# A change to a kernel

A Trainium2 kernel in Tile. Each change is traced through the code before it is run; then its result is given, and at the end why.

## The inputs

From the reference program:

~~~python
kernel_name = 'mk_adj_resnorm_d1_adj_256_054488'
def setup_inputs(seed: int = 0):
    np.random.seed(seed)
    _w = jnp.asarray
    def _rec_inputs():
        import jax
        import jax.numpy as jnp
        _gk = jax.random.key(seed)
        x = -7.109e-05 + 0.9999 * jax.random.normal(jax.random.fold_in(_gk, 1), (8, 2048, 256), jnp.float32)
        _a = jax.random.bernoulli(jax.random.fold_in(_gk, 2), 0.00390625, (2048, 2048))
        _a = jnp.logical_or(_a, jnp.swapaxes(_a, -1, -2))
        _a = jnp.logical_or(_a, jnp.eye(2048, dtype=bool))
        adj = _a.astype(jnp.int32)
        return x, adj
    x, adj = _rec_inputs()
    def _L0_gnn_setup():
        import jax, jax.numpy as jnp
        import numpy as np
        EPS = 1e-05
        def _layernorm(x, g, b):
            mu = jnp.mean(x, axis=-1, keepdims=True)
            var = jnp.mean(jnp.square(x - mu), axis=-1, keepdims=True)
            return (x - mu) * jax.lax.rsqrt(var + EPS) * g + b
        key = jax.random.key(seed)
        ks = jax.random.split(key, 8)
        F, N, C, H = (4096, 64, 256, 8)
        x = jax.random.normal(ks[0], (F, N, C), dtype=jnp.float32)
        adj = jax.random.randint(ks[1], (N, N), 0, 2, dtype=jnp.int32)
        adj = jnp.maximum(adj, jnp.eye(N, dtype=jnp.int32))
        s = 1.0 / np.sqrt(C)
        w_qkv = jax.random.normal(ks[2], (C, 3 * C), dtype=jnp.float32) * s
        w1 = jax.random.normal(ks[3], (C, C), dtype=jnp.float32) * s
        b1 = jnp.zeros((C,), dtype=jnp.float32)
        w2 = jax.random.normal(ks[4], (C, C), dtype=jnp.float32) * s
        b2 = jnp.zeros((C,), dtype=jnp.float32)
        ln1_g = jnp.ones((C,), jnp.float32)
        ln1_b = jnp.zeros((C,), jnp.float32)
        ln2_g = jnp.ones((C,), jnp.float32)
        ln2_b = jnp.zeros((C,), jnp.float32)
        return {'x': x, 'adj': adj, 'w_qkv': w_qkv, 'ln1_g': ln1_g, 'ln1_b': ln1_b, 'ln2_g': ln2_g, 'ln2_b': ln2_b, 'w1': w1, 'b1': b1, 'w2': w2, 'b2': b2}
    _L0_gnn_all = _L0_gnn_setup()
    _L0_gnn_in = {k: v for k, v in _L0_gnn_all.items() if k in ('w_qkv', 'ln1_g', 'ln1_b', 'ln2_g', 'ln2_b', 'w1', 'b1', 'w2', 'b2', )}
    del _L0_gnn_all
    return {
        "x": x,
        "adj": adj,
        "L0_gnn_w_qkv": _L0_gnn_in["w_qkv"],
        "L0_gnn_ln1_g": _L0_gnn_in["ln1_g"],
        "L0_gnn_ln1_b": _L0_gnn_in["ln1_b"],
        "L0_gnn_ln2_g": _L0_gnn_in["ln2_g"],
        "L0_gnn_ln2_b": _L0_gnn_in["ln2_b"],
        "L0_gnn_w1": _L0_gnn_in["w1"],
        "L0_gnn_b1": _L0_gnn_in["b1"],
        "L0_gnn_w2": _L0_gnn_in["w2"],
        "L0_gnn_b2": _L0_gnn_in["b2"],
    }
~~~

## The kernel

This version passes the check below.

~~~python
import math
from collections import deque
from contextlib import ExitStack
import concourse.bass as bass
import concourse.tile as tile
from concourse import mybir
from concourse._compat import with_exitstack
from concourse.masks import make_identity
F32 = mybir.dt.float32
BF16 = mybir.dt.bfloat16
I32 = mybir.dt.int32
F8 = mybir.dt.float8e5
AF = mybir.ActivationFunctionType
ALU = mybir.AluOpType
AX = mybir.AxisListType
P = 128
H = 8
D = 32
CH = 512
EPS = 1e-5
SUM_MIN = 1e-25
SUM_MAX = 1e19
BANK, TURNED = -1, -2
MASKED = -57344.0
BIG = 2.0 ** 64
LOWEST = -3.0e38
def stats(nc, small, t, mhalf):
    st = small.tile([P, nc.vector.BN_STATS_DIM], F32, name="st")
    nc.vector.bn_stats(st, t)
    mv = small.tile([P, nc.vector.BN_AGGR_DIM], F32, name="mv")
    nc.vector.bn_aggr(mv, st)
    rs = small.tile([P, 1], F32, name="rs")
    nc.gpsimd.tensor_scalar(rs, mv[:, 1:2], EPS, 1.0, op0=ALU.add, op1=ALU.mult)
    nc.gpsimd.tensor_tensor(rs, rs, mhalf, ALU.pow)
    return mv, rs
def normalize(nc, dst, t, mv, rs):
    nc.vector.tensor_scalar(dst, t, mv[:, 0:1], rs, op0=ALU.subtract, op1=ALU.mult)
@with_exitstack
def fast_path(ctx, tc, cst, x, adj, out, RS):
    nc = tc.nc
    F, N, C = x.shape
    NCK, TPC, MB = N // CH, CH // P, N // P
    dp = ctx.enter_context(tc.tile_pool(name="dp", bufs=1, space=bass.MemoryType.DRAM))
    mkp = ctx.enter_context(tc.tile_pool(name="mkp", bufs=2))
    ld = ctx.enter_context(tc.tile_pool(name="ld", bufs=3))
    kp = ctx.enter_context(tc.tile_pool(name="kp", bufs=2 * NCK + 2))
    qp = ctx.enter_context(tc.tile_pool(name="qp", bufs=NCK + 1))
    vp = ctx.enter_context(tc.tile_pool(name="vp", bufs=2 * NCK + 2))
    pp = ctx.enter_context(tc.tile_pool(name="pp", bufs=10))
    work = ctx.enter_context(tc.tile_pool(name="work", bufs=1))
    yp = ctx.enter_context(tc.tile_pool(name="yp", bufs=2))
    op = ctx.enter_context(tc.tile_pool(name="op", bufs=1))
    small = ctx.enter_context(tc.tile_pool(name="small", bufs=4))
    ps_s = [ctx.enter_context(tc.tile_pool(name=f"ps_s{i}", bufs=1, space=bass.MemoryType.PSUM)) for i in range(3)]
    ps_x = [ctx.enter_context(tc.tile_pool(name=f"ps_x{i}", bufs=1, space=bass.MemoryType.PSUM)) for i in range(2)]
    ctx.enter_context(tc.manual_schedule())
    ident, identb, wqkv, w1s, w2s = cst["ident"], cst["identb"], cst["wqkv"], cst["w1s"], cst["w2s"]
    state = {"pair": 0, "side": None, "turn": 0, "turned": False}
    def score_pair():
        i = state["pair"]
        state["pair"] = (i + 1) % 3
        return ps_s[i].tile([P, 2, CH], F32, name=f"s{i}")
    def bank(dt=F32):
        shape = [P, CH] if dt == F32 else [P, 2, CH]
        if state["side"] is not None:
            i = 1 - state["side"]
            return ps_x[i].tile(shape, dt, name=f"x{i}")
        i = state["turn"]
        state["turn"] = (i + 1) % 5
        pool = ps_s[i] if i < 3 else ps_x[i - 3]
        return pool.tile(shape, dt, name=f"s{i}" if i < 3 else f"x{i - 3}")
    MD = dp.tile([NCK, P, MB, CH], F8, name="md")
    MK = {}
    def turn_mask(qc, mc):
        if mc == 0:
            MK[0, qc] = mkp.tile([P, MB, CH], F8, name="mask")
        cv = ld.tile([P, TPC, CH], BF16, name="in")
        for half in range(2):
            t = ld.tile([P, 2, CH], I32, name="in")
            q0 = qc * CH + half * 2 * P
            nc.sync.dma_start(t, adj[q0:q0 + 2 * P, mc * CH:(mc + 1) * CH].rearrange("(j p) m -> p j m", p=P))
            nc.vector.tensor_scalar(cv[:, 2 * half:2 * half + 2, :], t, 0.0, MASKED, op0=ALU.is_le, op1=ALU.mult)
            yield 1
        yield 1
        for half in range(2):
            yield BANK
            ps = bank(BF16)
            for r in range(2):
                for j in range(TPC):
                    rr = 2 * half + r
                    nc.tensor.transpose(ps[:, r, j * P:(j + 1) * P], cv[:, j, rr * P:(rr + 1) * P], identb)
            nc.scalar.copy(MK[0, qc][:, mc * TPC + 2 * half:mc * TPC + 2 * half + 2, :], ps, saturate=False)
        if mc == NCK - 1:
            nc.sync.dma_start(MD[qc], MK[0, qc])
    def load_mask(f, qc):
        MK[f, qc] = mkp.tile([P, MB, CH], F8, name="mask")
        nc.sync.dma_start(MK[f, qc], MD[qc])
    QT, KT, V = {}, {}, {}
    def project(f, c):
        xc = ld.tile([P, TPC, C], F32, name="in")
        nc.sync.dma_start(xc, x[f, c * CH:(c + 1) * CH, :].rearrange("(j p) c -> p j c", p=P))
        yield 3
        yield TURNED
        state["turned"] = True
        xT = work.tile([P, 2, CH], F32, name="turned")
        for a in range(2):
            yield BANK
            ps = bank()
            for j in range(TPC):
                nc.tensor.transpose(ps[:, j * P:(j + 1) * P], xc[:, j, a * P:(a + 1) * P], ident)
            nc.scalar.copy(xT[:, a, :], ps)
        yield 1
        for store, pool, name, k0 in ((KT, kp, "kT", C), (QT, qp, "qT", 0)):
            if store is QT:
                QT[f, c] = pool.tile([P, 2, CH], F32, name=name)
            for g in range(2):
                if store is KT:
                    KT[f, c, g] = pool.tile([P, CH], F32, name=name)
                yield BANK
                ps = bank()
                for a in range(2):
                    nc.tensor.matmul(ps, wqkv[:, a, k0 + g * P:k0 + (g + 1) * P], xT[:, a, :],
                                     start=(a == 0), stop=(a == 1))
                nc.scalar.copy(KT[f, c, g] if store is KT else QT[f, c][:, g, :], ps)
        for g in range(2):
            yield BANK
            v = vp.tile([P, TPC, P], F32, name="v")
            ps = bank()
            for j in range(TPC):
                for a in range(2):
                    nc.tensor.matmul(ps[:, j * P:(j + 1) * P], xT[:, a, j * P:(j + 1) * P],
                                     wqkv[:, a, 2 * C + g * P:2 * C + (g + 1) * P], start=(a == 0), stop=(a == 1))
            nc.scalar.copy(v, ps.rearrange("p (j c) -> p j c", c=P))
            V[f, c, g] = v
        state["turned"] = False
    PT, O, OT, RC = {}, {}, {}, {}
    def scores(item):
        f, qc, g, mb = item
        pt = PT[item] = pp.tile([P, 4, CH], F32, name="p")
        ps2 = [score_pair() for _ in range(2)]
        for half in (1, 0):
            for j in range(2):
                r = D * (2 * half + j)
                nc.tensor.matmul(ps2[half][:, j, :], KT[f, mb // TPC, g][r:r + D, (mb % TPC) * P:(mb % TPC + 1) * P],
                                 QT[f, qc][r:r + D, g, :], start=True, stop=True)
        for half, ps in enumerate(ps2):
            nc.vector.tensor_tensor(pt[:, 2 * half:2 * half + 2, :], ps,
                                    MK[f, qc][:, mb, None, :].to_broadcast([P, 2, CH]), ALU.add)
        nc.scalar.activation(pt, pt, AF.Exp, scale=1.0 / math.sqrt(D))
    LAST = MB - 1
    def values(item):
        f, qc, g, mb = item
        grp = (f, qc, g)
        if mb == 0:
            i = state["side"]
            O[grp] = ps_x[i].tile([P, CH], F32, name=f"x{i}")
        for h in range(4):
            r = D * h
            nc.tensor.matmul(O[grp][r:r + D, :], V[f, mb // TPC, g][:, mb % TPC, r:r + D], PT[item][:, h, :],
                             start=(mb == 0), stop=(mb == LAST))
        if mb == LAST:
            OT[grp] = op.tile([P, CH], F32, name=f"oT{g}")
            nc.scalar.copy(OT[grp], O.pop(grp))
    POOLED = (0, 3, 5, 8, 10, 12, 14)
    MOVED = ((1, 4, 7, 11), (2, 6, 9, 13))
    SUM = 4
    def add_up(item):
        f, qc, g, mb = item
        for chain in MOVED:
            if mb in chain[1:]:
                nc.gpsimd.dma_start(PT[f, qc, g, chain[0]], PT.pop(item), accum_op=ALU.add)
        if mb in POOLED[1:]:
            first = PT[f, qc, g, POOLED[0]]
            nc.gpsimd.tensor_tensor(first, first, PT.pop(item), ALU.add)
    def norm(t):
        mv = small.tile([P, TPC, nc.vector.BN_AGGR_DIM], F32, name="mv")
        for j in range(TPC):
            st = small.tile([P, nc.vector.BN_STATS_DIM], F32, name="st")
            nc.vector.bn_stats(st, t[:, j, :])
            nc.vector.bn_aggr(mv[:, j, :], st)
            if j % 2:
                yield 1
        rs = small.tile([P, TPC], F32, name="rs")
        nc.gpsimd.tensor_scalar(rs, mv[:, :, 1], EPS, 1.0, op0=ALU.add, op1=ALU.mult)
        nc.gpsimd.tensor_tensor(rs, rs, cst["mhalf"], ALU.pow)
        nb = small.tile([P, TPC], F32, name="nb")
        nc.gpsimd.tensor_tensor(nb, mv[:, :, 0], rs, ALU.mult)
        nc.gpsimd.tensor_scalar(nb, nb, -1.0, 1.0, op0=ALU.mult, op1=ALU.mult)
        yield 2
        for j in range(TPC):
            nc.scalar.activation(t[:, j, :], t[:, j, :], AF.Identity, bias=nb[:, j:j + 1], scale=rs[:, j:j + 1])
        yield 1
    def rows(v):
        return v[:, None, :].to_broadcast([P, TPC, C])
    def denominator(f, qc, g):
        grp = (f, qc, g)
        terms = [PT.pop((f, qc, g, LAST))] + [PT.pop((f, qc, g, chain[0])) for chain in MOVED + (POOLED,)]
        yield BANK
        ps = bank()
        for n, term in enumerate(terms):
            for h in range(4):
                r = D * h
                nc.tensor.matmul(ps[r:r + D, :], cst["ones"], term[:, h, :], start=(n == 0), stop=(n == 3))
        dT = op.tile([P, CH], F32, name="dT")
        nc.scalar.copy(dT, ps)
        yield 1
        yield BANK
        ps = bank()
        for j in range(TPC):
            nc.tensor.transpose(ps[:, j * P:(j + 1) * P], dT[:, j * P:(j + 1) * P], ident)
        if g == 0:
            RC[f, qc] = op.tile([P, TPC, H], F32, name="rc")
        rc = RC[f, qc]
        den = ps.rearrange("p (j c) -> p j c", c=P)[:, :, ::D]
        nc.vector.reciprocal(rc[:, :, 4 * g:4 * g + 4], den)
        nc.vector.tensor_tensor(RS[:, 0], RS[:, 0], den, ALU.add)
        nc.vector.tensor_tensor(RS[:, 1], RS[:, 1], den, ALU.min)
        if g == 1:
            start(items.index((f, qc, g, LAST)) + SUM + 2, tail(f, qc), urgent=True)
    def tail(f, qc):
        rc = RC.pop((f, qc))
        xin = x[f, qc * CH:(qc + 1) * CH, :].rearrange("(j p) c -> p j c", p=P)
        y = yp.tile([P, TPC, C], F32, name="y")
        for gg in range(2):
            oT = OT.pop((f, qc, gg))
            yield BANK
            ps = bank()
            for j in range(TPC):
                nc.tensor.transpose(ps[:, j * P:(j + 1) * P], oT[:, j * P:(j + 1) * P], ident)
            nc.vector.tensor_tensor(y[:, :, gg * P:(gg + 1) * P].rearrange("p j (h d) -> p j h d", d=D),
                                    ps.rearrange("p (j h d) -> p j h d", h=4, d=D),
                                    rc[:, :, 4 * gg:4 * gg + 4, None].to_broadcast([P, TPC, 4, D]), ALU.mult)
        yield 1
        nc.gpsimd.dma_start(y, xin, accum_op=ALU.add)
        yield 5
        yield from norm(y)
        yield TURNED
        state["turned"] = True
        yT = work.tile([P, 2, CH], F32, name="turned")
        for a in range(2):
            yield BANK
            ps = bank()
            for j in range(TPC):
                nc.tensor.transpose(ps[:, j * P:(j + 1) * P], y[:, j, a * P:(a + 1) * P], ident)
            nc.scalar.activation(yT[:, a, :], ps, AF.Identity, bias=cst["be1c"][:, a:a + 1], scale=cst["g1c"][:, a:a + 1])
        yield 1
        nc.gpsimd.tensor_tensor(y, y, rows(cst["g1r"]), ALU.mult)
        nc.gpsimd.tensor_tensor(y, y, rows(cst["be1b2r"]), ALU.add)
        hT = work.tile([P, 2, CH], F32, name="hT")
        for d in range(2):
            yield BANK
            ps = bank()
            for a in range(2):
                nc.tensor.matmul(ps, w1s[:, a, d * P:(d + 1) * P], yT[:, a, :], start=(a == 0), stop=(a == 1))
            nc.scalar.activation(hT[:, d, :], ps, AF.Relu, bias=cst["b1s"][:, d:d + 1], scale=1.0)
        state["turned"] = False
        yield 1
        z = y
        for jj in range(0, TPC, 2):
            yield BANK
            ps = bank()
            for j in range(jj, jj + 2):
                for d in range(2):
                    nc.tensor.matmul(ps[:, (j - jj) * C:(j - jj + 1) * C], hT[:, d, j * P:(j + 1) * P], w2s[:, d, :],
                                     start=(d == 0), stop=(d == 1))
            nc.vector.tensor_tensor(z[:, jj:jj + 2, :], ps.rearrange("p (b c) -> p b c", c=C), z[:, jj:jj + 2, :], ALU.add)
        yield 1
        yield from norm(z)
        nc.gpsimd.tensor_tensor(z, z, rows(cst["g2r"]), ALU.mult)
        nc.gpsimd.tensor_tensor(z, z, rows(cst["be2r"]), ALU.add)
        nc.gpsimd.dma_start(z, xin, accum_op=ALU.add)
        yield 7
        yield from norm(z)
        nc.sync.dma_start(out[f, qc * CH:(qc + 1) * CH, :].rearrange("(j p) c -> p j c", p=P), z)
    fill = []
    def start(t, gen, urgent=False):
        fill.insert(0 if urgent else len(fill), [t, gen, 1])
    def advance(t, banks):
        for e in list(fill):
            while e[0] <= t:
                if e[2] == BANK:
                    if not banks:
                        break
                    banks -= 1
                elif e[2] == TURNED and state["turned"]:
                    break
                e[2] = next(e[1], None)
                if e[2] is None:
                    fill.remove(e)
                    break
                if e[2] > 0:
                    e[0] = t + e[2]
    def mask_ahead(qc):
        for mc in range(NCK):
            yield from turn_mask(qc, mc)
    items = [(f, qc, g, mb) for f in range(F) for qc in range(NCK) for g in range(2) for mb in range(MB)]
    LEAD = 2
    AHEAD = [(NCK - 2, 0, MB // 2), (NCK - 1, 0, MB // 2), (NCK - 1, 1, 0), (NCK - 1, 1, MB // 2)]
    for c in range(NCK):
        for _ in project(0, c):
            pass
        for _ in turn_mask(0, c):
            pass
    state["side"] = 0
    for k in range(LEAD):
        scores(items[k])
    for t, (f, qc, g, mb) in enumerate(items):
        if mb == 0 and t:
            state["side"] = 1 - state["side"]
        if f == 0 and g == 0 and mb == 0 and qc + 1 < NCK:
            start(t, mask_ahead(qc + 1))
        if g == 1 and mb == 0 and (f or qc == NCK - 1) and (f + 1 < F or qc + 1 < NCK):
            load_mask(f + (qc + 1) // NCK, (qc + 1) % NCK)
        if f + 1 < F and (qc, g, mb) in AHEAD:
            start(t, project(f + 1, AHEAD.index((qc, g, mb))))
        if mb:
            hurry = (g, qc) == (1, NCK - 1) or (f and g == qc == 0 and mb < MB // 2)
            advance(t, 2 if hurry and mb % 2 else 1)
        if t + LEAD < len(items):
            nf, _, ng, nmb = items[t + LEAD]
            t0 = t
            while (nf, nmb // TPC, 1) not in V:
                advance(t0, 1)
                t0 += 1
            scores(items[t + LEAD])
        values(items[t])
        add_up(items[t])
        if mb == LAST:
            start(t + SUM, denominator(f, qc, g), urgent=True)
    t = len(items)
    while fill:
        t += 1
        advance(t, 1)
@with_exitstack
def general_path(ctx, tc, cst, x, adj, out):
    nc = tc.nc
    F, N, C = x.shape
    NT, NCK, TPC = N // P, N // CH, CH // P
    keep = ctx.enter_context(tc.tile_pool(name="gkeep", bufs=1))
    wk = ctx.enter_context(tc.tile_pool(name="gwork", bufs=1))
    small = ctx.enter_context(tc.tile_pool(name="gsmall", bufs=2))
    psp = ctx.enter_context(tc.tile_pool(name="gps", bufs=2, space=bass.MemoryType.PSUM))
    ident = cst["ident"]
    wqkv, w1s, w2s = cst["wqkv"], cst["w1s"], cst["w2s"]
    qsel = keep.tile([P, 2], F32, name="qsel")
    for i in range(4):
        for par in range(2):
            nc.gpsimd.memset(qsel[i * D:(i + 1) * D, par:par + 1], 1.0 / math.sqrt(D) / BIG if i % 2 == par else 0.0)
    KT = keep.tile([P, 2, N], F32, name="gk")
    QT = keep.tile([P, 2, N], F32, name="gq")
    V = keep.tile([P, NT, C], F32, name="gv")
    with tc.For_i(0, F, 1) as f:
        for c in range(NCK):
            xc = wk.tile([P, TPC, C], F32, name="gx")
            nc.sync.dma_start(xc, x[bass.ds(f, 1), c * CH:(c + 1) * CH, :].rearrange("o (j p) c -> p (o j) c", p=P))
            xT = wk.tile([P, 2, CH], F32, name="gxT")
            ps = psp.tile([P, 2, CH], F32, name="g")
            for a in range(2):
                for j in range(TPC):
                    nc.tensor.transpose(ps[:, a, j * P:(j + 1) * P], xc[:, j, a * P:(a + 1) * P], ident)
            nc.scalar.copy(xT, ps)
            for dst, k0 in ((KT, C), (QT, 0)):
                ps = psp.tile([P, 2, CH], F32, name="g")
                for g in range(2):
                    for a in range(2):
                        nc.tensor.matmul(ps[:, g, :], wqkv[:, a, k0 + g * P:k0 + (g + 1) * P], xT[:, a, :],
                                         start=(a == 0), stop=(a == 1))
                nc.scalar.copy(dst[:, :, c * CH:(c + 1) * CH], ps)
            ps = psp.tile([P, 2, CH], F32, name="g")
            psv = ps.rearrange("p a (b c) -> p (a b) c", c=C)
            for j in range(TPC):
                for a in range(2):
                    nc.tensor.matmul(psv[:, j, :], xT[:, a, j * P:(j + 1) * P], wqkv[:, a, 2 * C:],
                                     start=(a == 0), stop=(a == 1))
            nc.scalar.copy(V[:, c * TPC:(c + 1) * TPC, :], psv)
        with tc.For_i(0, N, P) as n0:
            xs = wk.tile([P, C], F32, name="gxs")
            nc.sync.dma_start(xs, x[bass.ds(f, 1), bass.ds(n0, P), :].rearrange("o p c -> p (o c)"))
            ai = wk.tile([P, N], I32, name="gai")
            nc.sync.dma_start(ai, adj[bass.ds(n0, P), :])
            adjs = wk.tile([P, N], F32, name="gadj")
            nc.vector.tensor_scalar(adjs, ai, 0.0, -1.0, op0=ALU.is_le, op1=ALU.mult)
            q = wk.tile([P, 2, P], F32, name="gqn")
            nc.vector.tensor_copy(q, QT[:, :, bass.ds(n0, P)])
            qz = wk.tile([P, 2, 2, P], F32, name="gqz")
            for par in range(2):
                nc.vector.tensor_scalar(qz[:, :, par, :], q, qsel[:, par:par + 1], None, op0=ALU.mult)
            y = wk.tile([P, C], F32, name="gy")
            for h in range(H):
                g, i = divmod(h, 4)
                j, par = divmod(i, 2)
                sm = wk.tile([P, N], F32, name="gsm")
                mx = small.tile([P, NCK], F32, name="gmx")
                for mc in range(NCK):
                    ps = psp.tile([P, CH], F32, name="g")
                    nc.tensor.matmul(ps, qz[64 * j:64 * j + 64, g, par, :],
                                     KT[64 * j:64 * j + 64, g, mc * CH:(mc + 1) * CH], start=True, stop=True)
                    nc.vector.tensor_tensor_reduce(
                        out=sm[:, mc * CH:(mc + 1) * CH], in0=ps, in1=adjs[:, mc * CH:(mc + 1) * CH], scale=BIG,
                        scalar=LOWEST, op0=ALU.add, op1=ALU.max, accum_out=mx[:, mc:mc + 1])
                nb = small.tile([P, 1], F32, name="gnb")
                nc.vector.tensor_reduce(nb, mx, AX.X, ALU.max, negate=True)
                sums = small.tile([P, 1], F32, name="gsum")
                nc.scalar.activation(sm, sm, AF.Exp, bias=nb, scale=1.0, accum_out=sums)
                rsum = small.tile([P, 1], F32, name="grs")
                nc.vector.reciprocal(rsum, sums)
                o = psp.tile([P, D], F32, name="go")
                for mc in range(NCK):
                    pt = psp.tile([P, TPC, P], F32, name="g")
                    for r in range(TPC):
                        nc.tensor.transpose(pt[:, r, :], sm[:, mc * CH + r * P:mc * CH + (r + 1) * P], ident)
                    pts = wk.tile([P, TPC, P], F32, name="gpt")
                    nc.scalar.copy(pts, pt)
                    for r in range(TPC):
                        m = mc * TPC + r
                        nc.tensor.matmul(o, pts[:, r, :], V[:, m, h * D:(h + 1) * D], start=(m == 0), stop=(m == NT - 1))
                nc.vector.tensor_scalar(y[:, h * D:(h + 1) * D], o, rsum, None, op0=ALU.mult)
            nc.vector.tensor_tensor(y, y, xs, ALU.add)
            mv, rs = stats(nc, small, y, cst["mhalf"][:, 0:1])
            normalize(nc, y, y, mv, rs)
            nc.vector.tensor_tensor(y, y, cst["g1r"], ALU.mult)
            nc.vector.tensor_tensor(y, y, cst["be1r"], ALU.add)
            py = psp.tile([P, 2, P], F32, name="g")
            for a in range(2):
                nc.tensor.transpose(py[:, a, :], y[:, a * P:(a + 1) * P], ident)
            yT = wk.tile([P, 2, P], F32, name="gyT")
            nc.scalar.copy(yT, py)
            ph = psp.tile([P, 2, P], F32, name="g")
            for d in range(2):
                for a in range(2):
                    nc.tensor.matmul(ph[:, d, :], w1s[:, a, d * P:(d + 1) * P], yT[:, a, :], start=(a == 0), stop=(a == 1))
            hT = wk.tile([P, 2, P], F32, name="ghT")
            for d in range(2):
                nc.scalar.activation(hT[:, d, :], ph[:, d, :], AF.Relu, bias=cst["b1s"][:, d:d + 1], scale=1.0)
            pf = psp.tile([P, C], F32, name="g")
            for d in range(2):
                nc.tensor.matmul(pf, hT[:, d, :], w2s[:, d, :], start=(d == 0), stop=(d == 1))
            z = wk.tile([P, C], F32, name="gz")
            nc.vector.tensor_tensor(z, pf, y, ALU.add)
            nc.vector.tensor_tensor(z, z, cst["b2r"], ALU.add)
            mv, rs = stats(nc, small, z, cst["mhalf"][:, 0:1])
            normalize(nc, z, z, mv, rs)
            nc.vector.tensor_tensor(z, z, cst["g2r"], ALU.mult)
            nc.vector.tensor_tensor(z, z, cst["be2r"], ALU.add)
            nc.vector.tensor_tensor(z, z, xs, ALU.add)
            mv, rs = stats(nc, small, z, cst["mhalf"][:, 0:1])
            normalize(nc, z, z, mv, rs)
            nc.sync.dma_start(out[bass.ds(f, 1), bass.ds(n0, P), :].rearrange("o p c -> p (o c)"), z)
@with_exitstack
def kernel_body(
    ctx: ExitStack,
    tc: tile.TileContext,
    x: bass.AP,
    adj: bass.AP,
    w_qkv: bass.AP,
    ln1_g: bass.AP,
    ln1_b: bass.AP,
    ln2_g: bass.AP,
    ln2_b: bass.AP,
    w1: bass.AP,
    b1: bass.AP,
    w2: bass.AP,
    b2: bass.AP,
    out: bass.AP,
):
    nc = tc.nc
    F, N, C = x.shape
    assert C == H * D == 2 * P and N % CH == 0
    NCK, TPC = N // CH, CH // P
    const = ctx.enter_context(tc.tile_pool(name="const", bufs=1))
    cst = {}
    def weight(name, src):
        t = cst[name] = const.tile([P, 2, src.shape[1]], F32, name=name)
        nc.scalar.dma_start(t, src.rearrange("(a p) k -> p a k", p=P))
    def row_of(pool, name, v):
        t = cst[name] = pool.tile([P, C], F32, name=name)
        nc.scalar.dma_start(t, bass.AP(tensor=v.tensor, offset=v.offset, ap=[[0, P], [1, C]]))
    def cols_of(name, v):
        t = cst[name] = const.tile([P, 2], F32, name=name)
        nc.scalar.dma_start(t, v.rearrange("(a p) -> p a", p=P))
    weight("wqkv", w_qkv)
    weight("w1s", w1)
    weight("w2s", w2)
    cols_of("b1s", b1)
    cols_of("g1c", ln1_g)
    cols_of("be1c", ln1_b)
    for name, v in (("g1r", ln1_g), ("g2r", ln2_g), ("be2r", ln2_b), ("be1b2r", ln1_b)):
        row_of(const, name, v)
    with tc.tile_pool(name="tmp", bufs=1) as tmp:
        row_of(tmp, "b2r", b2)
        nc.gpsimd.tensor_tensor(cst["be1b2r"], cst["be1b2r"], cst.pop("b2r"), ALU.add)
    cst["ident"] = const.tile([P, P], F32, name="ident")
    make_identity(nc, cst["ident"])
    cst["identb"] = const.tile([P, P], BF16, name="identb")
    nc.vector.tensor_copy(cst["identb"], cst["ident"])
    cst["ones"] = const.tile([P, D], F32, name="ones")
    nc.gpsimd.memset(cst["ones"], 1.0)
    cst["mhalf"] = const.tile([P, TPC], F32, name="mhalf")
    nc.gpsimd.memset(cst["mhalf"], -0.5)
    RS = const.tile([P, 2, TPC, H // 2], F32, name="RS")
    nc.gpsimd.memset(RS[:, 0], 0.0)
    nc.gpsimd.memset(RS[:, 1], 1.0)
    fast_path(tc, cst, x, adj, out, RS)
    with tc.tile_pool(name="gd", bufs=1) as gd, \
            tc.tile_pool(name="gdp", bufs=1, space=bass.MemoryType.PSUM) as gdp:
        ok = gd.tile([P, 2], F32, name="ok")
        nc.vector.tensor_reduce(ok[:, 0:1], RS[:, 0].rearrange("p a b -> p (a b)"), AX.X, ALU.add)
        nc.vector.tensor_reduce(ok[:, 1:2], RS[:, 1].rearrange("p a b -> p (a b)"), AX.X, ALU.min)
        nc.vector.tensor_scalar(ok[:, 0:1], ok[:, 0:1], SUM_MAX, None, op0=ALU.is_le)
        nc.vector.tensor_scalar(ok[:, 1:2], ok[:, 1:2], SUM_MIN, None, op0=ALU.is_ge)
        ps = gdp.tile([2, 1], F32, name="okp")
        nc.tensor.matmul(ps, ok, cst["ones"][:, 0:1], start=True, stop=True)
        n_ok = gd.tile([2, 1], F32, name="nok")
        nc.vector.tensor_copy(n_ok, ps)
        ps1 = gdp.tile([1, 1], F32, name="okq")
        nc.tensor.matmul(ps1, n_ok, cst["ones"][0:2, 0:1], start=True, stop=True)
        bad = gd.tile([1, 1], I32, name="bad")
        nc.vector.tensor_scalar(bad, ps1, 2.0 * P, None, op0=ALU.is_lt)
        flag = nc.values_load(bad[0:1, 0:1], min_val=0, max_val=1)
    with tc.If(flag > 0):
        with tc.tile_pool(name="grow", bufs=1) as grow:
            row_of(grow, "be1r", ln1_b)
            row_of(grow, "b2r", b2)
            general_path(tc, cst, x, adj, out)
_PRE = "L0_gnn_"
_INS = ["x", "adj"] + [_PRE + n for n in ("w_qkv", "ln1_g", "ln1_b", "ln2_g", "ln2_b", "w1", "b1", "w2", "b2")]
_OUTS = [((8, 2048, 256), "float32")]
def kernel(**inputs):
    import numpy as _np
    import concourse.bacc as _bacc
    import concourse.tile as _tile
    from concourse import mybir as _mybir
    from concourse.bass_utils import run_bass_kernel_spmd as _run
    nc = _bacc.Bacc("TRN2", target_bir_lowering=False, num_devices=1)
    arrays, args = {}, []
    for name in _INS:
        a = _np.ascontiguousarray(inputs[name])
        arrays[f"in_{name}_dram"] = a
        args.append(nc.dram_tensor(f"in_{name}_dram", a.shape, _mybir.dt.from_np(a.dtype), kind="ExternalInput").ap())
    for i, (shape, dtype) in enumerate(_OUTS):
        dt = _mybir.dt.from_np(_np.dtype(dtype))
        args.append(nc.dram_tensor(f"out_{i}_dram", shape, dt, kind="ExternalOutput").ap())
    with _tile.TileContext(nc) as tc:
        kernel_body(tc, *args)
    r = _run(nc, [arrays], core_ids=[0])
    return r.results[0]["out_0_dram"]
~~~

## The check

Each version is built for the chip and then run in the instruction-level simulator with its race detector on. The run must end, and the outputs must be finite and agree with the reference within bounds. A version can fail by a data race, a semaphore race, a deadlock, NaN or inf, wrong values, a read of memory that it has not written, or a refusal by the build. The simulator fills memory that was never written with NaN and refuses most reads of bytes that still belong to an earlier tile. Tile gives a tile its slot at its first write; tiles of one tag take their slots in the order in which the code first writes them, while other ready work may be reordered; a deadlock over slots is found when the kernel is built.

## Change 1, to the kernel above

~~~diff
--- before.py
+++ after.py
@@ -161,8 +161,9 @@
         if mb == LAST:
             OT[grp] = op.tile([P, CH], F32, name=f"oT{g}")
             nc.scalar.copy(OT[grp], O.pop(grp))
-    POOLED = (0, 3, 5, 8, 10, 12, 14)
-    MOVED = ((1, 4, 7, 11), (2, 6, 9, 13))
+    POOLED = (0, 3, 6, 8, 11, 13, 15)
+    MOVED = ((1, 4, 7, 10), (2, 5, 9, 12))
+    ALONE = 14
     SUM = 4
     def add_up(item):
         f, qc, g, mb = item
@@ -178,8 +179,7 @@
             st = small.tile([P, nc.vector.BN_STATS_DIM], F32, name="st")
             nc.vector.bn_stats(st, t[:, j, :])
             nc.vector.bn_aggr(mv[:, j, :], st)
-            if j % 2:
-                yield 1
+            yield 1
         rs = small.tile([P, TPC], F32, name="rs")
         nc.gpsimd.tensor_scalar(rs, mv[:, :, 1], EPS, 1.0, op0=ALU.add, op1=ALU.mult)
         nc.gpsimd.tensor_tensor(rs, rs, cst["mhalf"], ALU.pow)
@@ -189,12 +189,12 @@
         yield 2
         for j in range(TPC):
             nc.scalar.activation(t[:, j, :], t[:, j, :], AF.Identity, bias=nb[:, j:j + 1], scale=rs[:, j:j + 1])
-        yield 1
+            yield 1
     def rows(v):
         return v[:, None, :].to_broadcast([P, TPC, C])
     def denominator(f, qc, g):
         grp = (f, qc, g)
-        terms = [PT.pop((f, qc, g, LAST))] + [PT.pop((f, qc, g, chain[0])) for chain in MOVED + (POOLED,)]
+        terms = [PT.pop((f, qc, g, ALONE))] + [PT.pop((f, qc, g, chain[0])) for chain in MOVED + (POOLED,)]
         yield BANK
         ps = bank()
         for n, term in enumerate(terms):
@@ -207,7 +207,7 @@
         yield BANK
         ps = bank()
         for j in range(TPC):
-            nc.tensor.transpose(ps[:, j * P:(j + 1) * P], dT[:, j * P:(j + 1) * P], ident)
+            nc.tensor.transpose(ps[:, j * P:(j + 1) * P], dT[:, j::TPC], ident)
         if g == 0:
             RC[f, qc] = op.tile([P, TPC, H], F32, name="rc")
         rc = RC[f, qc]
@@ -219,14 +219,14 @@
             start(items.index((f, qc, g, LAST)) + SUM + 2, tail(f, qc), urgent=True)
     def tail(f, qc):
         rc = RC.pop((f, qc))
-        xin = x[f, qc * CH:(qc + 1) * CH, :].rearrange("(j p) c -> p j c", p=P)
+        xin = x[f, qc * CH:(qc + 1) * CH, :].rearrange("(p j) c -> p j c", p=P)
         y = yp.tile([P, TPC, C], F32, name="y")
         for gg in range(2):
             oT = OT.pop((f, qc, gg))
             yield BANK
             ps = bank()
             for j in range(TPC):
-                nc.tensor.transpose(ps[:, j * P:(j + 1) * P], oT[:, j * P:(j + 1) * P], ident)
+                nc.tensor.transpose(ps[:, j * P:(j + 1) * P], oT[:, j::TPC], ident)
             nc.vector.tensor_tensor(y[:, :, gg * P:(gg + 1) * P].rearrange("p j (h d) -> p j h d", d=D),
                                     ps.rearrange("p (j h d) -> p j h d", h=4, d=D),
                                     rc[:, :, 4 * gg:4 * gg + 4, None].to_broadcast([P, TPC, 4, D]), ALU.mult)
@@ -245,6 +245,7 @@
             nc.scalar.activation(yT[:, a, :], ps, AF.Identity, bias=cst["be1c"][:, a:a + 1], scale=cst["g1c"][:, a:a + 1])
         yield 1
         nc.gpsimd.tensor_tensor(y, y, rows(cst["g1r"]), ALU.mult)
+        yield 1
         nc.gpsimd.tensor_tensor(y, y, rows(cst["be1b2r"]), ALU.add)
         hT = work.tile([P, 2, CH], F32, name="hT")
         for d in range(2):
@@ -267,11 +268,13 @@
         yield 1
         yield from norm(z)
         nc.gpsimd.tensor_tensor(z, z, rows(cst["g2r"]), ALU.mult)
+        yield 1
         nc.gpsimd.tensor_tensor(z, z, rows(cst["be2r"]), ALU.add)
+        yield 1
         nc.gpsimd.dma_start(z, xin, accum_op=ALU.add)
         yield 7
         yield from norm(z)
-        nc.sync.dma_start(out[f, qc * CH:(qc + 1) * CH, :].rearrange("(j p) c -> p j c", p=P), z)
+        nc.sync.dma_start(out[f, qc * CH:(qc + 1) * CH, :].rearrange("(p j) c -> p j c", p=P), z)
     fill = []
     def start(t, gen, urgent=False):
         fill.insert(0 if urgent else len(fill), [t, gen, 1])
~~~

### Trace

1. Hunks in order.
 - `POOLED`, `MOVED`, `ALONE = 14`: regroup the `p` tiles (pool `pp`, 10 slots).
 - `norm`: one `yield 1` per `bn_stats` and one per `activation`, so `mv`, `rs`, `nb` and `t` live longer.
 - `denominator`: `terms` takes tile 14, and the transpose reads `dT[:, j::TPC]`.
 - `tail`: `xin` becomes `(p j)`, and the transpose reads `oT[:, j::TPC]`.
 - A `yield 1` between the g1r and be1b2r operations, one between g2r and be2r, and one before the second accumulating DMA.
 - The output DMA becomes `(p j)`.

2. Does the regrouping cover 16 tiles? POOLED is 0,3,6,8,11,13,15; MOVED is 1,4,7,10 and 2,5,9,12; alone is 14. Each appears once. `values` reads item 15 before `add_up` pops it. There are four terms, matching `stop=(n == 3)`. Values agree.

3. Slots of `p`. With mb=2 of the next group, `scores` writes its tile 4. Live are the old 14 and three old heads, plus new 0,1,2,3,4: 9 of 10. At mb=3 `denominator` is issued before `scores`, and the old four end. It fits.

4. Row order. Slice `j::4` of 512 columns has 128 elements (3,7,...,511 for j=3), so partition p receives query 4p+j. `rearrange("(p j) c -> p j c")` puts row 4p+j at [p, j]. `rc` comes from `dT` with the same slice, and `out` uses the same map. `yT`, `hT` and `z` keep [j, p] among themselves. `project` and the masks keep the old order on both sides. The stepped fp32 read starts on a multiple of 4 bytes and takes its partitions from dim 0, as the Trainium skill's SBUF page asks. Correct values.

5. The added yields change when `tail` ends. Question: does `yp` with `bufs=2` still suffice? `tail` holds `y` (alias `z`) from the first `tensor_tensor` to the output DMA. A new tail begins every 32 items, so tail k must finish before tail k+2 writes its `y`.

6. Undisturbed case, tail(0,0), step u counted from the start of qc=1. `advance` is not called at mb=0 (u=16,32,48).
 - Banks at 5, 6; DMA at 7; stats 12–15; rs at 17; activations 19–22.
 - `TURNED` at 23; banks 23, 24; multiply 25; add and hT 26, 27; z 28, 29.
 - Norm: 30, 31, 33, 34, rs 35, activations 37–40; 41, 42, DMA 43.
 - Norm: 50–53, rs 54, activations 56–59, output at 60.
 The third tail starts at 69, so the margin is 9 steps.

7. Tail(0,1), step s counted from f=0, qc=2. Here `mask_ahead(3)` starts at 0 and `project(1, 0)` at 8 (AHEAD entry (2,0,8)). `advance(t, 1)` gives one bank per step. Urgent entries stand in front, and mask stands before project.
 - `denominator` takes banks 3, 4; the tail 5, 6; its DMA is at 7.
 - Mask takes 7, 8; 11, 12; 15, 17; and, because `denominator(0,2,0)` takes 19, 20, then 21, 22.
 - Project loads at 8 (`yield 3`) and sets `state["turned"] = True` at 11, since no tail holds it. Its banks: 13, 14 (xT), 18, 23 (KT), 24, 25 (QT), 26, 27 (V). It clears the flag at 27.

8. The same tail: stats 12–15, rs 17, activations 19–22, `TURNED` at 23, where the flag is true, so `break`. It is looked at before project, so it also breaks at 27 and proceeds at 28. Banks 28, 29; multiply 30; add and first hT 31; 32 has no advance; second hT 33; first z 34. `denominator(0,2,1)` takes 35, 36, and tail(0,2), inserted in front, takes 37, 38. Second z 39.

9. Onward: stats 40–43, rs 44, activations 46, 47, 49, 50 (48 skipped), multiply 51, add 52, DMA 53, `yield 7`. Then stats 60–63, 64 skipped, rs 65, `yield 2`, activations 67, 68, 69, 70, output DMA 71.

10. Tail(0,3): its LAST is s=63, so `denominator(0,3,1)` runs at 67 and 68 and starts the tail at 63+4+2=69. At 69 (f=1, mb=5, `hurry`) there are two banks. The entry stands first in `fill`, so both of its `tensor_tensor` writes to `y` are issued before the activation that tail(0,1) issues at 69, and before its activation of 70 and its output DMA of 71. Tail(0,2) began at 37 and is also unfinished. Both `y` slots are occupied.

11. Could the `while ... not in V` loop reorder this? `project(1, 1)` starts at 40, turns at 43 and ends at 50. `project(1, 2)` loads at 49 and ends at 57. So the scores of s=62, 66 and 70 find their V. `project(1, 3)` is first needed at s=74. No extra `advance` happens before 69.

12. Does the slot wait close a cycle? VectorE's write of the third `y` needs tail(0,1)'s slot, released only after its last activation and output DMA. The scores issued at s=69 put their mask add on VectorE behind that write, and the `Exp` on ScalarE needs the add. Tail(0,1)'s activation of s=70 is behind that `Exp`. The Trainium skill's PSUM page gives ScalarE and VectorE strict FIFO queues, so neither can pass. `tc.manual_schedule()` is taken to keep code order; its implementation is not printed.

13. Did the old timing avoid this? Old tail(0,1) was also held until 28, then hT 30, 31, z 33, 34, norm 35–39, DMA 40, norm from 47, output about 53. That is well before 69. The added yields cost about 18 steps.

14. Other places. `small` has four slots per tag, and at most two norms overlap. `rc` and `oT` are still read at tail steps 5 and 6, before rewriting. `turned` stays guarded by its flag. The accumulating DMAs have tracked accesses to `y`. Nothing earlier fails.

15. Weighing: coverage, row order and `p` slots hold. The third `y` asks for a slot whose last readers come later in the fixed order, two steps short, and this does not depend on run timing. The forecast is a deadlock over slots found at the build; the remaining doubt is a miscount of steps or a freer schedule.

Verdict before the run: it deadlocks (chance of passing: 10 in 100).

### Result

The version deadlocked.

~~~text
DeadlockException: Deadlock detected!
Tile x1_3570 (needed by I-3571, InstMatmult from kernel.py::229) is waiting for a slot of tag 'x1' (without tag= or offset=, a tile's tag is its name) of pool 'ps_x1' (bufs=1); all of that tag's slots are held by x1_3564.
Tile y_3563 (needed by I-3569, InstTensorTensor from kernel.py::230) is waiting for a slot of tag 'y' (without tag= or offset=, a tile's tag is its name) of pool 'yp' (bufs=2); all of that tag's slots are held by y_1962, y_2751.
If the tiles on a line above must be live at the same time, raise bufs= for their tag or give some of them another tag.
  line 546, in kernel: with _tile.TileContext(nc) as tc:
~~~

## Trying a fix

Steps 7 to 10 already found this fault: y_3563 is the third `y`, opened by tail(0,3) at s=69, while y_1962 and y_2751 are those of tail(0,1), unfinished until 71, and tail(0,2). The x1_3570 wait follows: x1_3564's reader I-3569 is the write that waits. One repair is a third slot, paid for by the spare slot of `p`.

~~~diff
--- before.py
+++ after.py
@@ -47,7 +47,7 @@
     qp = ctx.enter_context(tc.tile_pool(name="qp", bufs=NCK + 1))
     vp = ctx.enter_context(tc.tile_pool(name="vp", bufs=2 * NCK + 2))
-    pp = ctx.enter_context(tc.tile_pool(name="pp", bufs=10))
+    pp = ctx.enter_context(tc.tile_pool(name="pp", bufs=9))
     work = ctx.enter_context(tc.tile_pool(name="work", bufs=1))
-    yp = ctx.enter_context(tc.tile_pool(name="yp", bufs=2))
+    yp = ctx.enter_context(tc.tile_pool(name="yp", bufs=3))
     op = ctx.enter_context(tc.tile_pool(name="op", bufs=1))
     small = ctx.enter_context(tc.tile_pool(name="small", bufs=4))
~~~

Tail(0,3) gets a free `y` at 69, and tail(0,1) ends long before the next tail begins near 101. The printed tiles sum to about 206 of 208 KiB, so a third 4 KiB `y` alone would likely not fit; one 8 KiB `p` less leaves about 202. The risk is `p`: its peak of 9 at mb=2 now fills the pool exactly, before the denominator at mb=3 frees four. A miscount there could deadlock again. Chance of passing: 87 in 100.

The patched version passed the check.

The run confirms that three `y` slots and nine `p` slots suffice in this issue order; it was not run on a chip. It does not confirm the space total, or that a third `y` needed the `p` slot, since neither hunk ran alone. The patch cures the fault by supplying the missing slot and keeps all of change 1. It gives up the spare `p` slot, so the peak of nine at mb=2 leaves none free.

## Why change 1 failed

The rule is that, in a fixed issue order, a first write that waits for a slot never gets one when, for every tile that holds a slot, the last use stands behind that write, in the same queue or through work that depends on it. A later last use that does not stand behind the write can still free the slot. Here `bufs=2`, the step count and the message show both slots held, and step 12 gives the chain that puts the last uses of `tail(0, 1)` behind the write. Before the change `tail(0, 1)` issued its output DMA at about 53, well ahead of the start at 69, so two slots of `y` were enough.

On a chip. The build stops while the instructions are being ordered, so no program exists and nothing reaches a chip.

The trace in hindsight. The forecast was right, by the real cause. Steps 8 to 10 decided it and hold. Recounting gives the same bank steps, 9 of 10 `p` slots, 53 for the old output and 18 steps of added delay. Step 12 rested on an assumption, that `tc.manual_schedule()` keeps code order; the deadlock supports it. It also left out the second wait, the transpose held on `x1`. The patched version keeps the regrouped chains, the `j::TPC` row order and every added yield, so the result settles steps 2 to 4 for this check, step 3 with its count of 9 as the whole pool.

To carry over. When yields are added to coroutines that share a slot pool under a fixed issue order, recount the slowest instance with its bank and flag waits, and check whether a newer instance is served before the one whose slot it needs.
